# A change to a kernel

A Trainium2 kernel in raw Bass. Each change is traced through the code before it is run; then its result is given, and at the end why.

## The inputs

From the reference program:

~~~python
kernel_name = 'mk_cond_resid_d4_seqx_r8_a8b869'
~~~

The reference program's inputs, by name, type and shape:

~~~text
x: float32 [8, 128, 512]
itok_Bx16_0_63: int32 [8, 16]
itok_B_207_1644: int32 [8]
condB_coeff: float32 [8]
itok_B_2_6: int32 [8]
itok_B_3_7: int32 [8]
mask_Bx4096x4096_ik1: int32 [8, 512, 512]
L0_cond_Wq: float32 [4096, 512]
L0_cond_Wk: float32 [1024, 512]
L0_cond_Wv: float32 [1024, 512]
L0_cond_Wo: float32 [512, 4096]
L0_cond_q_norm_w: float32 [128]
L0_cond_k_norm_w: float32 [128]
L0_cond_k_cache: float32 [64, 32, 8, 128]
L0_cond_v_cache: float32 [64, 32, 8, 128]
L1_cond_W: float32 [512, 512]
L1_cond_b: float32 [512]
L2_cond_W_gate: float32 [1376, 512]
L2_cond_W_up: float32 [1376, 512]
L2_cond_W_down: float32 [512, 1376]
L2_cond_A_gate: float32 [1, 16, 16, 512]
L2_cond_B_gate: float32 [1, 16, 1376, 16]
L2_cond_A_up: float32 [1, 16, 16, 512]
L2_cond_B_up: float32 [1, 16, 1376, 16]
L2_cond_A_down: float32 [1, 16, 16, 1376]
L2_cond_B_down: float32 [1, 16, 512, 16]
L3_cond_weight: float32 [8, 512, 512]
~~~

## The kernel

This version passes the check below. Parts that the changes do not touch are left out, as marked.

~~~python
from contextlib import ExitStack
import numpy as np
import concourse.bass as bass
from concourse import mybir
F32 = mybir.dt.float32
F32R = mybir.dt.float32r
BF16 = mybir.dt.bfloat16
I32 = mybir.dt.int32
U32 = mybir.dt.uint32
ALU = mybir.AluOpType
ACT = mybir.ActivationFunctionType
P = 128
B, S, DM = 8, 128, 512
DC = DM // P
D = 128
HK, G = 8, 4
PAGES, PSIZE, NPP = 64, 32, 16
L = NPP * PSIZE
LC = L // P
KEYS = L + S
KC = KEYS // P
# ... lines 22 to 29 left out
NFREE = 512
# ... lines 31 to 34 left out
PAIRS, QUAD = 2, 4
# ... lines 36 to 42 left out
def three_pass(pe, out, l_hi, l_lo, r_hi, r_lo, first, last):
    pe.matmul(out, l_hi, r_hi, start=first, stop=False)
    pe.matmul(out, l_hi, r_lo, start=False, stop=False)
    return pe.matmul(out, l_lo, r_hi, start=False, stop=last)
# ... lines 47 to 50 left out
def make_identity(nc, pool, ident, step):
    pool.memset(ident, 0.0).then_inc(step, 1)
# ... lines 53 to 55 left out
def attention(nc, x, xT, ints, floats, wq, wkv, wo, k_cache, kT_cache, v_cache, kT_pages, v_pages, ident, xres, wq_raw, shared, dense, loads):
    with ExitStack() as ctx:
        def sb(name, shape, dt=F32):
            return ctx.enter_context(nc.sbuf_tensor("at_" + name, shape, dt))
        def sem(name):
            return ctx.enter_context(nc.semaphore(name))
        ps = ctx.enter_context(nc.psum_tensor("at_ps", [P, 8 * NFREE], F32))
        def bank(n, cols=NFREE):
            return ps[:, n * NFREE:n * NFREE + cols]
        SCORE_PARTS = [(0, KEYS // 2), (KEYS // 2, KEYS)]
# ... lines 66 to 74 stand in the diff
        wo_raw = wq_raw
        wqT_hi = sb("wqT_hi", [P, DC, G * D], F32R)
        wqT_lo = sb("wqT_lo", [P, DC, G * D], F32R)
        wkvT_hi = sb("wkvT_hi", [P, DC, 2 * D], F32R)
        wkvT_lo = sb("wkvT_lo", [P, DC, 2 * D], F32R)
        woT_hi = sb("woT_hi", [P, G, DM], F32R)
        woT_lo = sb("woT_lo", [P, G, DM], F32R)
        cos_kq, sin_kq = (t[:].rearrange("p (b q d) -> p b q d", b=B, q=2) for t in shared[1:3])
# ... lines 83 to 85 left out
        kT_hi = sb("kT_hi", [P, KEYS], F32R)
        kT_lo = sb("kT_lo", [P, KEYS], F32R)
        v_hi = [sb(f"v_hi{j}", [P, KC, D], F32R) for j in range(2)]
        v_lo = [sb(f"v_lo{j}", [P, KC, D], F32R) for j in range(2)]
# ... lines 90 to 94 left out
        u_k = sb("u_k", [P, D])
        w_k = sb("w_k", [P, D])
        k_rot = sb("k_rot", [P, D])
        square = sb("square", [P, G + 1, D], BF16)
        warm = sb("warm", [P, 2, G])
        sumsq = [sb(f"sumsq{j}", [P, G + 1]) for j in range(2)]
        d_eps = sb("d_eps", [P, G])
        minus_half = sb("minus_half", [P, G])
        inv_rms = [sb(f"inv_rms{j}", [P, G + 1]) for j in range(2)]
        scores = [sb(f"scores{j}", [P, KEYS]) for j in range(2)]
        neg_max = sb("neg_max", [P, G])
        row_sum = sb("row_sum", [P, G])
        row_inv = sb("row_inv", [P, G])
# ... lines 108 to 113 stand in the diff
        page_row = sb("page_row", [P, 1])
        page_idx = sb("page_idx", [P, 1], U32)
        ints_sb = sb("ints", [P, 4 * B], I32)
# ... lines 117 to 139 left out
        xT_done = sem("xT_done")
# ... lines 141 to 146 left out
        wo_hi_done = sem("wo_hi_done")
        wo_done = sem("wo_done")
# ... lines 149 to 155 left out
        v_loaded = [sem(f"v_loaded{j}") for j in range(2)]
        q_in_psum = sem("q_in_psum")
        kv_in_psum = sem("kv_in_psum")
# ... lines 159 to 165 stand in the diff
        scale_ready = sem("scale_ready")
        k_scale_ready = sem("k_scale_ready")
        v_hi_done = sem("v_hi_done")
# ... lines 169 to 172 left out
        kn_in_psum = sem("kn_in_psum")
        kn_hi_done = sem("kn_hi_done")
        kn_done = sem("kn_done")
# ... lines 176 to 183 left out
        pT_in_psum = sem("pT_in_psum")
        pT_hi_done = sem("pT_hi_done")
        pT_done = sem("pT_done")
        pv_done = sem("pv_done")
        oT_hi_done = sem("oT_hi_done")
        oT_done = sem("oT_done")
        y_in_psum = sem("y_in_psum")
        y_bank_free = sem("y_bank_free")
# ... lines 192 to 194 left out
        KV_GROUPS, WO_GROUPS = DC // 2, G
        def xT_raw(b):
            return xres[:, b, :].rearrange("p (c s) -> p c s", c=DC)
        def upto(g, b, per, k=0):
            return g * (B * per) + (b * per + k)
        def by_row(g):
            return isinstance(g, int) and g == 0
        def pages_keys(raw):
            return raw[:].rearrange("p c d -> p (c d)").rearrange("p (n c m) -> p c n m", n=NPP, c=LC)
        def in_pages(tile):
# ... lines 205 to 219 stand in the diff
            sp.dma_start(ints_sb[:, 0:2 * B + 1], ints).then_inc(small_loaded, 16)
            sp.dma_start(floats_sb[:, 0:2 * D + HALF + 2 + B], floats).then_inc(small_loaded, 16)
            def load_tokens(b):
                sp.dma_start(xT_raw(b), xT[b].rearrange("p (c s) -> p c s", c=DC)).then_inc(xT_then_x_loaded[b], 16)
            def load_x(b):
                sp.dma_start(xres[:, b, :], x[b]).then_inc(xT_then_x_loaded[b], 16)
# ... lines 226 to 228 left out
            def load_wo(g):
                sp.dma_start(wo_raw[:], wo[bass.ds(g, 1)].rearrange("o p h d -> p (o h) d")).then_inc(wo_loaded, 16)
# ... lines 231 to 236 left out
            sp.wait_ge(xT_done, 2)
            for b in range(2):
                load_x(b)
            def load_keys_values(g, b):
                at = bass.ds(g * (B * NPP) + b * NPP, NPP)
# ... lines 242 to 249 left out
            def group(g, last):
                for b in range(B):
                    g2, b2 = following(*following(g, b))
# ... lines 253 to 287 left out
        def _(pool):
# ... lines 289 to 301 left out
            def stage_pages(g, step):
                if step or not isinstance(g, int) or g:
                    wait_apart(pool, kv_stored, g * 64 + step * 16, pool_passed)
                if step % 2 == 0:
                    pool.tensor_scalar(page_row[:], page_row[:], 1.0, None, ALU.add).then_inc(page_step, 1)
# ... lines 307 to 314 left out
            def rotate_k(g, b):
                pool.wait_ge(k_turned, upto(g, b, 1, 1))
                pool.tensor_tensor(k_rot[:, 0:HALF], u_k[:, 0:HALF], w_k[:, HALF:D], ALU.subtract)
                pool.tensor_tensor(k_rot[:, HALF:D], u_k[:, HALF:D], w_k[:, 0:HALF], ALU.add).then_inc(k_rot_done, 1)
            def rotate_q(g, b):
                pool.wait_ge(q_turned, upto(g, b, 1, 1))
                pool.tensor_tensor(q_rot[:, :, 0:HALF], u_q[:, :, 0:HALF], w_q[:, :, HALF:D], ALU.subtract)
# ... lines 322 to 328 stand in the diff
            def query_scale(g, b):
                j = b % 2
                pool.wait_ge(q_squared, upto(g, b, 1, 1))
                pool.tensor_tensor(inv_rms[j][:, 0:G], sumsq[j][:, 0:G], d_eps[:], ALU.add).then_inc(scale_ready, 1)
                pool.wait_ge(scale_ready, upto(g, b, 2, 1))
                pool.tensor_tensor(inv_rms[j][:, 0:G], inv_rms[j][:, 0:G], minus_half[:], ALU.pow).then_inc(scale_ready, 1)
            def qkv_group(g, n):
                cs = slice(2 * (n - DC), 2 * (n - DC) + 2)
                wait_apart(pool, wkv_hi_done, g * KV_GROUPS + n - DC + 1, pool_passed)
                pool.tensor_tensor(wkvT_lo[:, cs, :], wkv_raw[:, cs, :], wkvT_hi[:, cs, :].bitcast(F32), ALU.subtract).then_inc(wkv_done, 1)
            def wo_group(g, n):
                wait_apart(pool, wo_hi_done, g * WO_GROUPS + n + 1, pool_passed)
                pool.tensor_tensor(woT_lo[:, n, :], wo_raw[:, n, :], woT_hi[:, n, :].bitcast(F32), ALU.subtract).then_inc(wo_done, 1)
            def normalise(g, b, h):
                wait_apart(pool, inv_done, upto(g, b, G, h + 1), pool_passed)
                pool.tensor_scalar(probs[:, h, :], probs[:, h, :], row_inv[:, h:h + 1], 1.0, ALU.mult, ALU.mult).then_inc(probs_done, 1)
            pool.wait_ge(iota_done, 4)
            pool.wait_ge(small_loaded, 32)
            pool.tensor_scalar(kqw_sb[:, 0:D], kqw_sb[:, 0:D], float(np.sqrt(D)), 1.0, ALU.mult, ALU.mult).then_inc(norms_ready, 1)
            pool.tensor_scalar(kqw_sb[:, D:2 * D], kqw_sb[:, D:2 * D], -1.0, 1.0, ALU.mult, ALU.mult).then_inc(norms_ready, 1)
            pool.tensor_scalar(key_idx[:], table_sb, float(HK * PSIZE // LC), block_f, ALU.mult, ALU.add).then_inc(idx_ready, 1)
# ... lines 350 to 352 left out
            pool.tensor_scalar(page_row[:], page_col, float(2 * HK), 1.0, ALU.mult, ALU.add).then_inc(page_step, 1)
            for n in range(KV_GROUPS):
                qkv_group(0, DC + n)
            gather(1, k_rows, k_raw, k_loaded)
            gather(1, v_rows, v_raw, v_loaded)
            pool.wait_ge(page_step, 1)
            rotate_q(0, 0)
# ... lines 360 to 372 stand in the diff
                        pool.wait_ge(kc_in_psum, b + 1)
                        pool.wait_ge(v_cache_done, b + 1)
                        gather(b2, k_rows, k_raw, k_loaded)
# ... lines 376 to 398 stand in the diff
                pool.tensor_scalar(dense.coeff2[:], coeff_sb, 2.0, 1.0, ALU.mult, ALU.mult).then_inc(dense.ready, 1)
                pool.tensor_scalar(dense.minus_coeff[:], coeff_sb, -1.0, 1.0, ALU.mult, ALU.mult).then_inc(dense.ready, 1)
                pool.wait_ge(dense.w_loaded, 16)
                for c in range(DC):
                    at = wq_raw[:, c, c * P:(c + 1) * P]
                    pool.tensor_tensor(at, at, ident[:], ALU.add).then_inc(dense.ready, 1)
# ... lines 405 to 409 left out
        def _(act):
            def tokens(b):
                act.wait_ge(xT_then_x_loaded[b], 16)
                act.activation(xT_hi[:, :, b * S:(b + 1) * S], xT_raw(b), ACT.Copy).then_inc(xT_hi_done, 1)
            def masks(bs):
                for b in bs:
                    act.activation(mask[:, b, 0:L], key_no, ACT.Relu, scale=MASKED, bias=mask_bias[:, b:b + 1]).then_inc(mask_done, 1)
            def hi(out, src, ready, count, done):
                act.wait_ge(ready, count)
                act.activation(out, src, ACT.Copy).then_inc(done, 1)
            def qkv_group(g, n, first=False):
                cs = slice(2 * (n - DC), 2 * (n - DC) + 2)
                out, src = (wqT_hi[:, n, :], wq_raw[:, n, :]) if n < DC else (wkvT_hi[:, cs, :], wkv_raw[:, cs, :])
                if not first:
                    act.wait_ge(q_in_psum if n < DC else kv_in_psum, g * B)
                hi(out, src, wqkv_loaded, g * 32 + 32, wq_hi_done if n < DC else wkv_hi_done)
            def wo_group(g, n):
                if not (isinstance(g, int) and g == 0):
                    act.wait_ge(y_in_psum, g * B)
                hi(woT_hi[:, n, :], wo_raw[:, n, :], wo_loaded, g * 16 + 16, wo_hi_done)
            def cached_values(g, b):
                j = b % 2
                if by_row(g):
                    hi(v_hi[j][:, 0:LC, :], v_raw[j][:], v_loaded[j], (b // 2 + 1) * 16, v_hi_done)
                else:
                    hi(v_hi[j][:, 0:LC, :], v_raw[j][:], vp_loaded[j], g * (B // 2 * 16) + (b // 2 + 1 - B // 2) * 16, v_hi_done)
            def cached_keys(g, b):
                if by_row(g):
                    hi(kT_hi[:, 0:L], bank(KC_BANK), kc_in_psum, b + 1, kc_hi_done)
# ... lines 439 to 452 stand in the diff
            def exps(g, b, h):
                act.wait_ge(scores_done, upto(g, b, G, h + 1))
# ... lines 455 to 465 stand in the diff
            act.activation(warm[:, 0], minus_half[:], ACT.Sin)
            act.wait_ge(mask_bias_done, 1)
            tokens(0)
            masks(range(6))
            for n in (DC, DC + 1, 0, 1, 2, 3):
                qkv_group(0, n, first=True)
            for j, (t, out) in enumerate(((sin_t, sin_kq), (cos_t, cos_kq))):
                act.wait_ge(angles_ready, j + 1)
# ... lines 474 to 524 stand in the diff
            group(HK - 1, True)
        @block.vector
        def _(dve):
            steps = [0]
            def link(ins):
# ... lines 530 to 536 stand in the diff
                angle3 = angle.rearrange("p (b f) -> p b f", b=B)
                link(dve.tensor_scalar(seq_f[:], seq_i, tok_f, None, ALU.add))
                dve.tensor_scalar(mask_bias[:], seq_i, -MASKED, 0.5 * MASKED, ALU.mult, ALU.add).then_inc(mask_bias_done, 1)
                link(dve.tensor_tensor(angle3, seq_f[:].unsqueeze(2).broadcast_to([P, B, HALF]),
                                       invf_sb.unsqueeze(1).broadcast_to([P, B, HALF]), ALU.mult))
# ... lines 542 to 547 left out
                dve.tensor_scalar(cos_t, cos_t, -1.0, float(np.pi / 2), ALU.mult, ALU.add).then_inc(angles_ready, 1)
# ... lines 549 to 556 left out
            def lo(out, src, hi_part, hi_done, count, done):
                dve.wait_ge(hi_done, count)
                dve.tensor_tensor(out, src, hi_part.bitcast(F32), ALU.subtract).then_inc(done, 1)
            def tokens(b):
                at = slice(b * S, (b + 1) * S)
                lo(xT_lo[:, :, at], xT_raw(b), xT_hi[:, :, at], xT_hi_done, b + 1, xT_done)
# ... lines 563 to 570 stand in the diff
            def cached_keys(g, b):
                if by_row(g):
                    lo(kT_lo[:, 0:L], bank(KC_BANK), kT_hi[:, 0:L], kc_hi_done, b + 1, kc_done)
                else:
                    lo(in_pages(kT_lo[:, 0:L]), pages_keys(k_raw[b % 2]), in_pages(kT_hi[:, 0:L]), kc_hi_done, upto(g, b, 1, 1), kc_done)
            def turn_q(g, b, part):
                q3 = bank(project_bank(g, b)).rearrange("p (h d) -> p h d", h=G)
                if part == 0:
                    if by_row(g):
                        dve.wait_ge(tables_ready, b + 1)
                    dve.wait_ge(q_in_psum, upto(g, b, 1, 1))
# ... lines 582 to 596 stand in the diff
                dve.wait_ge(scores_in_psum, upto(g, b, G, h + 1))
                wait_apart(dve, scale_ready, upto(g, b, 2, 2), dve_passed)
                dve.tensor_tensor_reduce(out=scores[h % 2][:], in0=slot(h), in1=mask[:, b, :],
                                         scale=inv_rms[b % 2][:, h:h + 1], scalar=3.0e38, op0=ALU.add, op1=ALU.min,
                                         accum_out=neg_max[:, h:h + 1]).then_inc(scores_done, 1)
# ... lines 602 to 604 left out
            def add_y(g, b):
                at = (b - 1) % B
# ... lines 607 to 619 stand in the diff
            tokens(0)
            for n in range(DC):
                qkv_group(0, n)
            table(0)
            turn_q(0, 0, 0)
# ... lines 625 to 688 stand in the diff
            group(0, True, False)
# ... lines 690 to 698 stand in the diff
        @block.tensor
        def _(pe):
            pe.wait_ge(ident_step, 2)
            def cached_keys(g, b):
                j = b % 2
                pe.wait_ge(k_loaded[j], (b // 2 + 1) * 16)
                for c in range(LC):
                    ins = pe.transpose(bank(KC_BANK)[:, c * P:(c + 1) * P], k_raw[j][:, c, :], ident[:])
                ins.then_inc(kc_in_psum, 1)
            def project_q(g, b, cs, first=False):
                at = slice(b * S, (b + 1) * S)
                if by_row(g):
                    pe.wait_ge(xT_done, b + 1)
                if cs[0] == 0 and not first:
                    pe.wait_ge(qT_done, upto(g, b, 1))
                for c in cs:
                    if b == 0:
                        pe.wait_ge(wq_done, g * DC + c + 1)
                    ins = three_pass(pe, bank(project_bank(g, b)), xT_hi[:, c, at], xT_lo[:, c, at], wqT_hi[:, c, :], wqT_lo[:, c, :], c == 0, c == DC - 1)
                if c == DC - 1:
# ... lines 719 to 733 stand in the diff
                for h in range(G):
                    ins = pe.transpose(bank(Q_BANK)[:, h * S:(h + 1) * S], q_rot[:, h, :], ident[:])
                ins.then_inc(qT_in_psum, 1)
            def score(g, b, h):
# ... lines 738 to 744 left out
                for part, k in enumerate(slice(*p) for p in SCORE_PARTS):
                    if part == 1 and h == 0:
                        pe.wait_ge(kn_done, upto(g, b, 1, 1))
                    ins = three_pass(pe, slot(h)[:, k], qh[:, q], ql[:, q], kT_hi[:, k], kT_lo[:, k], True, True)
                ins.then_inc(scores_in_psum, 1)
# ... lines 750 to 779 stand in the diff
            project_q(0, 0, range(DC), first=True)
            project_kv(0, 0)
# ... lines 782 to 822 stand in the diff
            group(HK - 1, False, True)
            output(HK, 0, range(G))
# ... lines 825 to 827 left out
class DenseWeights:
    def __init__(self, ctx, nc, t, masks, staged):
# ... lines 830 to 833 left out
        self.ready = ctx.enter_context(nc.semaphore("ds_ready"))
        self.mask_loaded = [ctx.enter_context(nc.semaphore(f"ds_mask_loaded{j}")) for j in range(4)]
        self.done = ctx.enter_context(nc.semaphore("ds_weights_done"))
# ... lines 837 to 840 left out
    def weights(self, dve, b, c):
        if b == 0 and c == 0:
            dve.wait_ge(self.ready, 2 + DC)
        if c == 0:
            dve.wait_ge(self.mask_loaded[MASK_TILE[b]], MASK_USE[b] * 16)
        at = self.rows(b)[:, c, :]
        dve.scalar_tensor_tensor(out=at, in0=at.bitcast(I32), scalar=self.coeff2[:, b:b + 1], in1=self.staged[:, c, :],
                                 op0=ALU.mult, op1=ALU.add).then_inc(self.done, 1)
def swiglu_buffers(ctx, nc, shared):
    def sb(name, shape, dt=F32):
        return ctx.enter_context(nc.sbuf_tensor("sw_" + name, shape, dt))
    def sem(name):
        return ctx.enter_context(nc.semaphore("sw_" + name))
# ... lines 854 to 872 left out
class SwigluLoads:
# ... lines 874 to 878 left out
    def weights(self, eng, n):
        e, c, j = self.early, n % FC, n % 3
        eng.dma_start(e["wgu_raw"][j][:], self.t["sw_gu"][c]).then_inc(e["w_loaded"][j], 16)
        eng.dma_start(e["wd_raw"][j][:], self.t["sw_down"][c]).then_inc(e["w_loaded"][j], 16)
# ... lines 883 to 903 left out
def dense_swiglu(nc, ident, xres, staging, shared, dense, bias, sel_in, early, loads, ids, weight, out):
    with ExitStack() as ctx:
        def sb(name, shape, dt=F32):
            return ctx.enter_context(nc.sbuf_tensor("sw_" + name, shape, dt))
        def sem(name):
            return ctx.enter_context(nc.semaphore("sw_" + name))
        ps = ctx.enter_context(nc.psum_tensor("sw_ps", [P, 8, NFREE], F32))
        GATE, UP, DOWN, TD, SIDE = 0, 1, 2, 6, 7
# ... lines 912 to 940 left out
        def x1_parts(b):
            if b < QUAD:
                return x1_hi[b % 2][:].rearrange("p (c s) -> p c s", c=DC), x1_lo[b % 2][:].rearrange("p (c s) -> p c s", c=DC)
            at = slice((b - QUAD) * S, (b - QUAD + 1) * S)
# ... lines 945 to 992 left out
        xT_done = sem("xT_done")
# ... lines 994 to 1028 left out
        Y_BANK = [SIDE, SIDE, SIDE, GATE, SIDE, GATE, UP, SIDE]
# ... lines 1030 to 1093 left out
        def _(pool):
            def diagonal(i):
                pool.wait_ge(w3_loaded[i % 3], 16 * (i // 3) + 16)
                for k in range(DC):
                    at = w3_raw[i % 3][:, k, k * P:(k + 1) * P]
# ... lines 1099 to 1120 left out
        def _(act):
            def hi(out_hi, src, done, scale=1.0):
                act.activation(out_hi, src, ACT.Copy, scale=scale).then_inc(done, 1)
# ... lines 1124 to 1151 left out
            def tokens(b, bank):
                act.wait_ge(x_in_psum, b + 1)
                hi(x_hi[b // QUAD][:, :, (b % QUAD) * S:(b % QUAD + 1) * S], ps[:, bank, :].rearrange("p (c s) -> p c s", c=DC), xT_hi_done)
            def ranks(n, bank):
                act.wait_ge(t_in_psum, n + 1)
                src = ps[:, bank, :].rearrange("p (m s) -> p m s", m=2)
                for i in range(2):
                    q, at = slice(64 * i, 64 * i + 64), slice(i * S, (i + 1) * S)
# ... lines 1160 to 1291 left out
            def lo(out, src, hi_part, hi_done, count, done, scale=None):
                dve.wait_ge(hi_done, count)
                h = hi_part.bitcast(F32)
                if scale is None:
                    dve.tensor_tensor(out, src, h, ALU.subtract).then_inc(done, 1)
                else:
                    dve.scalar_tensor_tensor(out=out, in0=src, scalar=scale, in1=h, op0=ALU.mult, op1=ALU.subtract).then_inc(done, 1)
# ... lines 1299 to 1316 left out
            def tokens(b, bank):
                at = slice((b % QUAD) * S, (b % QUAD + 1) * S)
                lo(x_lo[b // QUAD][:, :, at], ps[:, bank, :].rearrange("p (c s) -> p c s", c=DC), x_hi[b // QUAD][:, :, at], xT_hi_done, b + 1, xT_done)
# ... lines 1320 to 1438 left out
            def tokens(b, bank):
                pe.wait_ge(x2_done, b + 1)
                for c in range(DC):
                    ins = pe.transpose(ps[:, bank, c * S:(c + 1) * S], xres[:, b, c * P:(c + 1) * P], ident[:])
                ins.then_inc(x_in_psum, 1)
# ... lines 1444 to 1584 left out
def stages(nc, t, kT_pages, v_pages, out):
    with ExitStack() as ctx:
        xres = ctx.enter_context(nc.sbuf_tensor("xres", [P, B, DM], F32))
        staging = ctx.enter_context(nc.sbuf_tensor("staging", [P, DC, DM], F32))
        ident = ctx.enter_context(nc.sbuf_tensor("ident", [P, P], F32))
        shared = [ctx.enter_context(nc.sbuf_tensor(f"shared{j}", [P, DC * DM], F32)) for j in range(3)]
        dense = DenseWeights(ctx, nc, t, shared, staging)
# ... lines 1592 to 1606 left out
    both = lambda name: np.stack([take(f"{name}_gate"), take(f"{name}_up")])
# ... lines 1608 to 1651 left out
~~~

## The check

Each version is built for the chip and then run in the instruction-level simulator with its race detector on. The run must end, and the outputs must be finite and agree with the reference within bounds. A version can fail by a data race, a semaphore race, a deadlock, NaN or inf, wrong values, a read of memory that it has not written, or a refusal by the build. The simulator fills memory that was never written with NaN and refuses most reads of bytes that still belong to an earlier tile.

## Change 1, to the kernel above

~~~diff
--- before.py
+++ after.py
@@ -66,9 +66,16 @@
         def slot(h):
             at = 2 * (h % 2) * NFREE + NFREE - SCORE_PARTS[1][0]
             return ps[:, at:at + KEYS]
-        Q_BANK, KV_BANK, O_BANK, Y_BANK = 4, 5, 6, 7
-        PROBS_BANK = [0, 1, 2, 3, 0]
-        KC_BANK = 3
+        Q_BANK, KV_BANK, KC_BANK = 4, 5, 3
+        def o_bank(b):
+            return 7 - b % 2
+        def y_bank(b):
+            return 6 + b % 2
+        def probs_bank(b, c):
+            return [0, 1, 2, y_bank(b), 3][c]
+        def kv_half(b, at, cols):
+            at += KV_BANK * NFREE + (b % 2) * 2 * D
+            return ps[:, at:at + cols]
         xT_hi = sb("xT_hi", [P, DC, B * S], F32R)
         xT_lo = sb("xT_lo", [P, DC, B * S], F32R)
         wkv_raw = sb("wkv_raw", [P, DC, 2 * D])
@@ -108,6 +115,7 @@
         probs = sb("probs", [P, G, KEYS])
         pT_hi = [sb(f"pT_hi{j}", [P, G * S], F32R) for j in range(3)]
         pT_lo = [sb(f"pT_lo{j}", [P, G * S], F32R) for j in range(3)]
+        RING = len(pT_hi)
         oT_hi = sb("oT_hi", [P, G * S], F32R)
         oT_lo = sb("oT_lo", [P, G * S], F32R)
         kv_stage = shared[0]
@@ -159,7 +167,8 @@
         q_turned = sem("q_turned")
         q_squared = sem("q_squared")
         q_rot_done = sem("q_rot_done")
-        kv_read = sem("kv_read")
+        k_squared = sem("k_squared")
+        v_new_hi_done = sem("v_new_hi_done")
         k_turned = sem("k_turned")
         v_new_done = sem("v_new_done")
         k_rot_done = sem("k_rot_done")
@@ -205,15 +214,8 @@
             return tile.rearrange("p (c n m) -> p c n m", c=LC, n=NPP)
         def following(g, b):
             return (g, b + 1) if b + 1 < B else (g + 1, 0)
-        def weight_groups(b, slot, last):
-            groups = {0: {2: [0, 1], 3: [2, 3]}}
-            if not last:
-                groups[B - 2] = {0: [0, 1, 2], 1: [3], 3: [4, 5]}
-            return groups.get(b, {}).get(slot, [])
-        def split_apart(b, n):
-            return b == 0 or n >= DC
         def project_bank(g, b):
-            return Y_BANK if by_row(g) and b == 1 else Q_BANK
+            return o_bank(0) if by_row(g) and b == 1 else Q_BANK
         block = ctx.enter_context(nc.Block())
         @block.sync
         def _(sp):
@@ -322,7 +324,7 @@
                 pool.tensor_tensor(q_rot[:, :, HALF:D], u_q[:, :, HALF:D], w_q[:, :, 0:HALF], ALU.add).then_inc(q_rot_done, 1)
             def key_scale(g, b):
                 j = b % 2
-                pool.wait_ge(kv_read, upto(g, b, 1, 1))
+                pool.wait_ge(k_squared, upto(g, b, 1, 1))
                 pool.tensor_tensor(inv_rms[j][:, G:G + 1], sumsq[j][:, G:G + 1], d_eps[:, 0:1], ALU.add).then_inc(k_scale_ready, 1)
                 pool.wait_ge(k_scale_ready, upto(g, b, 2, 1))
                 pool.tensor_tensor(inv_rms[j][:, G:G + 1], inv_rms[j][:, G:G + 1], minus_half[:, 0:1], ALU.pow).then_inc(k_scale_ready, 1)
@@ -360,13 +362,16 @@
             key_scale(0, 0)
             rotate_k(0, 0)
             query_scale(0, 0)
-            rotate_q(0, 1)
+            key_scale(0, 1)
+            rotate_k(0, 1)
             def group(g, first, last):
                 for b in range(B):
                     g1, b1 = following(g, b)
                     g2, b2 = following(g1, b1)
                     more, more2 = not (last and b == B - 1), not (last and b >= B - 2)
                     by_row = first and b < B - 2
+                    if more:
+                        rotate_q(g1, b1)
                     for h in range(G):
                         normalise(g, b, h)
                     if by_row:
@@ -376,23 +381,20 @@
                         gather(b2, v_rows, v_raw, v_loaded)
                     if more:
                         query_scale(g1, b1)
-                        key_scale(g1, b1)
                     if b == 0:
                         wo_group(g, 0)
-                    if more:
-                        rotate_k(g1, b1)
+                        wo_group(g, 1)
+                    if more2:
+                        key_scale(g2, b2)
+                        rotate_k(g2, b2)
+                    if b == 0:
+                        wo_group(g, 2)
+                        wo_group(g, 3)
                     if not last and 1 <= b < 5:
                         stage_pages(g, b - 1)
-                    if b == 0:
-                        wo_group(g, 1)
-                        wo_group(g, 2)
-                    if b == B - 2 and not last:
+                    if b == B - 3 and not last:
                         qkv_group(g + 1, DC)
                         qkv_group(g + 1, DC + 1)
-                    if more2:
-                        rotate_q(g2, b2)
-                    if b == 0:
-                        wo_group(g, 3)
                     if last and b == 3:
                         prepare_dense()
             def prepare_dense():
@@ -439,14 +441,15 @@
                 else:
                     hi(in_pages(kT_hi[:, 0:L]), pages_keys(k_raw[b % 2]), kT_loaded[b % 2],
                        g * (B // 2 * 16) + (b // 2 + 1 - B // 2) * 16, kc_hi_done)
-            def new_kv(g, b):
+            def key_squares(g, b):
                 j = b % 2
                 act.wait_ge(kv_in_psum, upto(g, b, 1, 1))
-                act.activation(square[:, G, :], bank(KV_BANK, D), ACT.Square, accum_out=sumsq[j][:, G:G + 1])
-                act.activation(v_hi[j][:, LC, :], bank(KV_BANK)[:, D:2 * D], ACT.Copy).then_inc(kv_read, 1)
+                act.activation(square[:, G, :], kv_half(b, 0, D), ACT.Square, accum_out=sumsq[j][:, G:G + 1]).then_inc(k_squared, 1)
+            def new_values(g, b):
+                act.activation(v_hi[b % 2][:, LC, :], kv_half(b, D, D), ACT.Copy).then_inc(v_new_hi_done, 1)
             def squares(g, b):
                 j = b % 2
-                act.wait_ge(q_turned, upto(g, b, 1, 1))
+                act.wait_ge(q_in_psum, upto(g, b, 1, 1))
                 for h in range(G):
                     ins = act.activation(square[:, h, :], bank(project_bank(g, b))[:, h * D:(h + 1) * D], ACT.Square, accum_out=sumsq[j][:, h:h + 1])
                 ins.then_inc(q_squared, 1)
@@ -455,11 +458,11 @@
                 act.activation(probs[:, h, :], scores[h % 2][:], ACT.Exp, bias=neg_max[:, h:h + 1], scale=-1.0,
                                accum_out=row_sum[:, h:h + 1]).then_inc(exp_done, 1)
             def probs_T(g, b, c):
-                if c >= 3:
-                    act.wait_ge(pv_done, upto(g, b, KC, c - 2))
-                hi(pT_hi[c % 3][:], bank(PROBS_BANK[c]), pT_in_psum, upto(g, b, KC, c + 1), pT_hi_done)
+                if c >= RING:
+                    act.wait_ge(pv_done, upto(g, b, KC, c - RING + 1))
+                hi(pT_hi[c % RING][:], bank(probs_bank(b, c)), pT_in_psum, upto(g, b, KC, c + 1), pT_hi_done)
             def new_keys(g, b):
-                hi(kT_hi[:, L:KEYS], bank(KV_BANK, S), kn_in_psum, upto(g, b, 1, 1), kn_hi_done)
+                hi(kT_hi[:, L:KEYS], kv_half(b, 0, S), kn_in_psum, upto(g, b, 1, 1), kn_hi_done)
             def queries(g, b):
                 hi(qT_hi[b % 2][:], bank(Q_BANK), qT_in_psum, upto(g, b, 1, 1), qT_hi_done)
             act.wait_ge(iota_done, 4)
@@ -474,51 +477,61 @@
                 act.activation(out[:, :, 1, HALF:D], t.rearrange("p (b f) -> p b f", b=B), ACT.Sin).then_inc(sincos_ready, 1)
             tokens(1)
             cached_keys(0, 0)
-            new_kv(0, 0)
+            key_squares(0, 0)
+            new_values(0, 0)
             squares(0, 0)
             masks(range(6, 7))
             queries(0, 0)
+            key_squares(0, 1)
             masks(range(7, B))
             new_keys(0, 0)
+            new_values(0, 1)
             act.activation(warm[:, 1], minus_half[:], ACT.Exp)
-            squares(0, 1)
+            tokens(2)
             def group(g, last):
                 for b in range(B):
                     g1, b1 = following(g, b)
                     more, more2 = not (last and b == B - 1), not (last and b >= B - 2)
-                    def weights(slot):
-                        for n in weight_groups(b, slot, last):
-                            if b < 2:
-                                wo_group(g, n)
-                            else:
-                                qkv_group(g + 1, n)
+                    if more:
+                        squares(g1, b1)
+                    if b == B - 2 and not last:
+                        qkv_group(g + 1, 0)
                     for h in range(G):
                         exps(g, b, h)
                     if by_row(g) and b == 0:
                         cached_values(0, 0)
                     if more:
+                        cached_values(g1, b1)
+                    if by_row(g) and b < B - 3:
+                        tokens(b + 3)
+                    if b == 0:
+                        wo_group(g, 0)
+                        wo_group(g, 1)
+                    if more and not by_row(g1):
+                        cached_keys(g1, b1)
+                    if more2:
+                        key_squares(*following(g1, b1))
+                    if more and by_row(g1):
+                        cached_keys(g1, b1)
+                    for c in range(RING):
+                        probs_T(g, b, c)
+                    if more:
                         queries(g1, b1)
-                    if by_row(g) and b < B - 2:
-                        tokens(b + 2)
-                    if more:
-                        cached_keys(g1, b1)
-                    weights(0)
-                    probs_T(g, b, 0)
-                    probs_T(g, b, 1)
-                    weights(1)
-                    if more:
-                        cached_values(g1, b1)
-                        new_kv(g1, b1)
-                    probs_T(g, b, 2)
-                    weights(2)
-                    probs_T(g, b, 3)
-                    probs_T(g, b, 4)
-                    weights(3)
-                    if more:
                         new_keys(g1, b1)
+                    for c in range(RING, KC):
+                        probs_T(g, b, c)
+                    if b == 0:
+                        wo_group(g, 2)
+                        wo_group(g, 3)
+                    if b == B - 3 and not last:
+                        qkv_group(g + 1, DC)
+                        qkv_group(g + 1, DC + 1)
+                    if b == B - 2 and not last:
+                        for n in range(1, DC):
+                            qkv_group(g + 1, n)
+                    hi(oT_hi[:], bank(o_bank(b)), pv_done, upto(g, b, KC, KC), oT_hi_done)
                     if more2:
-                        squares(*following(g1, b1))
-                    hi(oT_hi[:], bank(O_BANK), pv_done, upto(g, b, KC, KC), oT_hi_done)
+                        new_values(*following(g1, b1))
             group(0, False)
             with act.Fori(1, HK - 1) as g:
                 group(g, False)
@@ -530,7 +543,7 @@
                 steps[0] += 1
                 ins.then_inc(table_step, 1)
                 dve.wait_ge(table_step, steps[0])
-            dve.memset(neg_max[:], 0.0).then_inc(y_bank_free, 1)
+            dve.memset(neg_max[:], 0.0)
             dve.wait_ge(iota_done, 4)
             dve.wait_ge(small_loaded, 32)
             def turn_angles():
@@ -563,8 +576,6 @@
             def qkv_group(g, n):
                 out, src, h = (t[:, n, :] for t in (wqT_lo, wq_raw, wqT_hi))
                 lo(out, src, h, wq_hi_done, g * DC + n + 1, wq_done)
-            def wo_group(g, n):
-                lo(woT_lo[:, n, :], wo_raw[:, n, :], woT_hi[:, n, :], wo_hi_done, g * WO_GROUPS + n + 1, wo_done)
             def cached_values(g, b):
                 j = b % 2
                 lo(v_lo[j][:, 0:LC, :], v_raw[j][:], v_hi[j][:, 0:LC, :], v_hi_done, upto(g, b, 1, 1), v_cache_done)
@@ -582,15 +593,15 @@
                     dve.tensor_tensor(u_q[:], q3, cos_kq[:, b, 1:2, :].broadcast_to([P, G, D]), ALU.mult)
                 else:
                     dve.tensor_tensor(w_q[:], q3, sin_kq[:, b, 1:2, :].broadcast_to([P, G, D]), ALU.mult).then_inc(q_turned, 1)
-            def new_kv(g, b):
+            def turn_k(g, b):
+                scale = inv_rms[b % 2][:, G:G + 1]
+                dve.wait_ge(k_scale_ready, upto(g, b, 2, 2))
+                dve.scalar_tensor_tensor(out=u_k[:], in0=kv_half(b, 0, D), scalar=scale, in1=cos_kq[:, b, 0, :], op0=ALU.mult, op1=ALU.mult)
+                dve.scalar_tensor_tensor(out=w_k[:], in0=kv_half(b, 0, D), scalar=scale, in1=sin_kq[:, b, 0, :],
+                                         op0=ALU.mult, op1=ALU.mult).then_inc(k_turned, 1)
+            def new_values(g, b):
                 j = b % 2
-                scale = inv_rms[j][:, G:G + 1]
-                dve.wait_ge(kv_read, upto(g, b, 1, 1))
-                dve.tensor_tensor(v_lo[j][:, LC, :], bank(KV_BANK)[:, D:2 * D], v_hi[j][:, LC, :].bitcast(F32), ALU.subtract).then_inc(v_new_done, 1)
-                dve.wait_ge(k_scale_ready, upto(g, b, 2, 2))
-                dve.scalar_tensor_tensor(out=u_k[:], in0=bank(KV_BANK, D), scalar=scale, in1=cos_kq[:, b, 0, :], op0=ALU.mult, op1=ALU.mult)
-                dve.scalar_tensor_tensor(out=w_k[:], in0=bank(KV_BANK, D), scalar=scale, in1=sin_kq[:, b, 0, :],
-                                         op0=ALU.mult, op1=ALU.mult).then_inc(k_turned, 1)
+                lo(v_lo[j][:, LC, :], kv_half(b, D, D), v_hi[j][:, LC, :], v_new_hi_done, upto(g, b, 1, 1), v_new_done)
             def mask_and_max(g, b, h):
                 if h >= 2:
                     dve.wait_ge(exp_done, upto(g, b, G, h - 1))
@@ -607,13 +618,13 @@
                 if by_row(g) or b == 0:
                     dve.wait_ge(xT_then_x_loaded[at], 32)
                 dve.wait_ge(y_in_psum, upto(g, b, 1))
-                dve.tensor_tensor(xres[:, at, :], bank(Y_BANK), xres[:, at, :], ALU.add).then_inc(y_bank_free, 1)
+                dve.tensor_tensor(xres[:, at, :], bank(y_bank(at)), xres[:, at, :], ALU.add).then_inc(y_bank_free, 1)
             def probs_T(g, b, c):
-                lo(pT_lo[c % 3][:], bank(PROBS_BANK[c]), pT_hi[c % 3][:], pT_hi_done, upto(g, b, KC, c + 1), pT_done)
+                lo(pT_lo[c % RING][:], bank(probs_bank(b, c)), pT_hi[c % RING][:], pT_hi_done, upto(g, b, KC, c + 1), pT_done)
             def new_keys(g, b):
-                lo(kT_lo[:, L:KEYS], bank(KV_BANK, S), kT_hi[:, L:KEYS], kn_hi_done, upto(g, b, 1, 1), kn_done)
+                lo(kT_lo[:, L:KEYS], kv_half(b, 0, S), kT_hi[:, L:KEYS], kn_hi_done, upto(g, b, 1, 1), kn_done)
             def attended(g, b):
-                lo(oT_lo[:], bank(O_BANK), oT_hi[:], oT_hi_done, upto(g, b, 1), oT_done)
+                lo(oT_lo[:], bank(o_bank(b)), oT_hi[:], oT_hi_done, upto(g, b, 1, 1), oT_done)
             def queries(g, b):
                 lo(qT_lo[b % 2][:], bank(Q_BANK), qT_hi[b % 2][:], qT_hi_done, upto(g, b, 1, 1), qT_done)
             turn_angles()
@@ -625,64 +636,63 @@
             turn_q(0, 0, 1)
             tokens(1)
             cached_keys(0, 0)
-            new_kv(0, 0)
+            new_values(0, 0)
+            turn_k(0, 0)
             table(1)
             queries(0, 0)
             new_keys(0, 0)
-            turn_q(0, 1, 0)
-            turn_q(0, 1, 1)
+            turn_k(0, 1)
+            new_values(0, 1)
+            tokens(2)
             dve.wait_ge(mask_done, B)
             def group(g, first, last):
                 for b in range(B):
                     g1, b1 = following(g, b)
                     more, more2 = not (last and b == B - 1), not (last and b >= B - 2)
-                    def weights(slot):
-                        for n in weight_groups(b, slot, last):
-                            if not split_apart(b, n):
-                                if b < 2:
-                                    wo_group(g, n)
-                                else:
-                                    qkv_group(g + 1, n)
+                    if more:
+                        turn_q(g1, b1, 0)
+                        turn_q(g1, b1, 1)
                     mask_and_max(g, b, 0)
                     mask_and_max(g, b, 1)
-                    if not (first and b == 0):
-                        attended(g, b)
                     inverse(g, b, 0)
                     mask_and_max(g, b, 2)
                     inverse(g, b, 1)
                     mask_and_max(g, b, 3)
+                    if b == B - 2 and not last:
+                        qkv_group(g + 1, 0)
                     inverse(g, b, 2)
                     inverse(g, b, 3)
                     if first and b == 0:
                         cached_values(0, 0)
                     if more:
-                        queries(g1, b1)
+                        cached_values(g1, b1)
+                    if not (first and b == 0):
+                        add_y(g, b)
+                    if last and b == B - 1:
+                        dense.weights(dve, 1, 0)
+                    if first and b < B - 3:
+                        tokens(b + 3)
                     if first and b < B - 2:
-                        tokens(b + 2)
                         table(b + 2)
                     if more:
                         cached_keys(g1, b1)
-                    weights(0)
-                    probs_T(g, b, 0)
-                    probs_T(g, b, 1)
-                    weights(1)
-                    if not (first and b == 0):
-                        add_y(g, b)
+                    for c in range(RING):
+                        probs_T(g, b, c)
                     if more:
-                        cached_values(g1, b1)
-                    probs_T(g, b, 2)
-                    if more:
-                        new_kv(g1, b1)
-                    weights(2)
-                    probs_T(g, b, 3)
-                    probs_T(g, b, 4)
-                    weights(3)
+                        queries(g1, b1)
+                        new_keys(g1, b1)
+                    for c in range(RING, KC):
+                        probs_T(g, b, c)
+                    if b == B - 2 and not last:
+                        for n in range(1, DC):
+                            qkv_group(g + 1, n)
                     if more2:
-                        turn_q(*following(g1, b1), 0)
-                    if more:
-                        new_keys(g1, b1)
+                        turn_k(*following(g1, b1))
+                    if last and b == B - 1:
+                        dense.weights(dve, 1, 1)
+                    attended(g, b)
                     if more2:
-                        turn_q(*following(g1, b1), 1)
+                        new_values(*following(g1, b1))
                     if last:
                         for c in {4: (0,), 5: (1,), 6: (2, 3)}.get(b, ()):
                             dense.weights(dve, 0, c)
@@ -690,9 +700,6 @@
             with dve.Fori(1, HK - 1) as g:
                 group(g, False, False)
             group(HK - 1, False, True)
-            dense.weights(dve, 1, 0)
-            dense.weights(dve, 1, 1)
-            attended(HK, 0)
             for b, c in ((1, 2), (1, 3), (2, 0), (2, 1)):
                 dense.weights(dve, b, c)
             add_y(HK, 0)
@@ -719,15 +726,18 @@
                     ins.then_inc(q_in_psum, 1)
             def project_kv(g, b):
                 at = slice(b * S, (b + 1) * S)
+                if by_row(g):
+                    pe.wait_ge(xT_done, b + 1)
                 if b == 0:
                     pe.wait_ge(wkv_done, g * KV_GROUPS + KV_GROUPS)
+                if not by_row(g) or b >= 2:
+                    pe.wait_ge(v_new_done, upto(g, b, 1, -1))
                 for c in range(DC):
-                    ins = three_pass(pe, bank(KV_BANK, 2 * D), xT_hi[:, c, at], xT_lo[:, c, at], wkvT_hi[:, c, :], wkvT_lo[:, c, :], c == 0, c == DC - 1)
+                    ins = three_pass(pe, kv_half(b, 0, 2 * D), xT_hi[:, c, at], xT_lo[:, c, at], wkvT_hi[:, c, :], wkvT_lo[:, c, :], c == 0, c == DC - 1)
                 ins.then_inc(kv_in_psum, 1)
             def new_keys(g, b):
                 pe.wait_ge(k_rot_done, upto(g, b, 1, 1))
-                pe.wait_ge(v_new_done, upto(g, b, 1, 1))
-                pe.transpose(bank(KV_BANK, S), k_rot[:], ident[:]).then_inc(kn_in_psum, 1)
+                pe.transpose(kv_half(b, 0, S), k_rot[:], ident[:]).then_inc(kn_in_psum, 1)
             def queries(g, b):
                 pe.wait_ge(q_rot_done, upto(g, b, 1, 1))
                 pe.wait_ge(q_squared, upto(g, b, 1, 1))
@@ -750,30 +760,29 @@
             def probs_T(g, b, c):
                 if c == 0:
                     pe.wait_ge(probs_done, upto(g, b, G, G))
-                if c == KC_BANK and by_row(g) and b + 1 < B:
+                if c == KC - 1 and by_row(g) and b + 1 < B:
                     pe.wait_ge(kc_done, b + 2)
-                if c == KC - 1:
-                    pe.wait_ge(pT_done, upto(g, b, KC, 1))
                 for h in range(G):
-                    ins = pe.transpose(bank(PROBS_BANK[c])[:, h * S:(h + 1) * S], probs[:, h, c * P:(c + 1) * P], ident[:])
+                    ins = pe.transpose(bank(probs_bank(b, c))[:, h * S:(h + 1) * S], probs[:, h, c * P:(c + 1) * P], ident[:])
                 ins.then_inc(pT_in_psum, 1)
             def times_v(g, b, c, first):
                 j = b % 2
                 if c == 0:
                     pe.wait_ge(v_cache_done, upto(g, b, 1, 1))
                     if not (first and b == 0):
-                        pe.wait_ge(oT_done, upto(g, b, 1))
+                        pe.wait_ge(y_bank_free, upto(g, b, 1))
+                if c == LC:
+                    pe.wait_ge(v_new_done, upto(g, b, 1, 1))
                 pe.wait_ge(pT_done, upto(g, b, KC, c + 1))
-                three_pass(pe, bank(O_BANK), v_hi[j][:, c, :], v_lo[j][:, c, :], pT_hi[c % 3][:], pT_lo[c % 3][:], c == 0, c == KC - 1).then_inc(pv_done, 1)
+                three_pass(pe, bank(o_bank(b)), v_hi[j][:, c, :], v_lo[j][:, c, :], pT_hi[c % RING][:], pT_lo[c % RING][:], c == 0, c == KC - 1).then_inc(pv_done, 1)
             def output(g, b, hs):
                 if hs[0] == 0:
-                    pe.wait_ge(y_bank_free, upto(g, b, 1))
                     pe.wait_ge(oT_done, upto(g, b, 1))
                 for h in hs:
                     if b == 1:
                         pe.wait_ge(wo_done, g * WO_GROUPS + h + 1)
                     q = slice(h * S, (h + 1) * S)
-                    ins = three_pass(pe, bank(Y_BANK), oT_hi[:, q], oT_lo[:, q], woT_hi[:, h, :], woT_lo[:, h, :], h == 0, h == G - 1)
+                    ins = three_pass(pe, bank(y_bank((b - 1) % B)), oT_hi[:, q], oT_lo[:, q], woT_hi[:, h, :], woT_lo[:, h, :], h == 0, h == G - 1)
                 if h == G - 1:
                     ins.then_inc(y_in_psum, 1)
             cached_keys(0, 0)
@@ -782,41 +791,36 @@
             project_q(0, 1, range(2), first=True)
             queries(0, 0)
             project_q(0, 1, range(2, DC), first=True)
+            project_kv(0, 1)
             new_keys(0, 0)
             def group(g, first, last):
                 for b in range(B):
                     g1, b1 = following(g, b)
                     more, more2 = not (last and b == B - 1), not (last and b >= B - 2)
-                    def project_ahead(cs):
-                        if more2:
-                            project_q(*following(g1, b1), cs)
-                    score(g, b, 0)
-                    score(g, b, 1)
-                    if more:
-                        queries(g1, b1)
-                    score(g, b, 2)
-                    score(g, b, 3)
+                    for h in range(G):
+                        score(g, b, h)
                     if not (first and b == 0):
                         output(g, b, range(G))
-                    if more:
-                        project_kv(g1, b1)
+                    if more2:
+                        project_kv(*following(g1, b1))
                     if more and by_row(g1):
                         pe.wait_ge(scores_done, upto(g, b, G, G))
                         cached_keys(g1, b1)
-                    for c in range(3):
+                    for c in range(RING):
                         probs_T(g, b, c)
-                    project_ahead(range(2))
-                    times_v(g, b, 0, first)
-                    times_v(g, b, 1, first)
-                    probs_T(g, b, 3)
-                    probs_T(g, b, 4)
-                    project_ahead(range(2, 3))
-                    times_v(g, b, 2, first)
-                    project_ahead(range(3, 4))
                     if more:
+                        queries(g1, b1)
                         new_keys(g1, b1)
-                    times_v(g, b, 3, first)
-                    times_v(g, b, 4, first)
+                    for c in range(RING, KC):
+                        probs_T(g, b, c)
+                    for c in range(RING):
+                        times_v(g, b, c, first)
+                    if more2:
+                        project_q(*following(g1, b1), range(1))
+                    for c in range(RING, KC):
+                        times_v(g, b, c, first)
+                    if more2:
+                        project_q(*following(g1, b1), range(1, DC))
             group(0, True, False)
             with pe.Fori(1, HK - 1) as g:
                 group(g, False, False)
~~~

### Trace

1. Hunks in order.
 - Banks: `o_bank(b)=7-b%2`, `y_bank(b)=6+b%2`, `probs_bank` c=3 in `y_bank(b)` and c=4 in bank 3; `kv_half` puts even and odd tokens in columns 0..255 and 256..511 of bank 5.
 - `RING`=3 replaces the literal 3.
 - Semaphores: `kv_read` becomes `k_squared` and `v_new_hi_done`.
 - `weight_groups` and `split_apart` go; first-row q of b=1 goes to bank 7.
 - Pool: `rotate_q` moves to the next iteration, key scale and rotation run two tokens ahead, and wo/wkv groups are reordered.
 - ACT: `new_kv` is split; `squares` waits on `q_in_psum` instead of `q_turned`; tokens run three ahead; the group is reordered.
 - DVE: the `y_bank_free` seed goes; `turn_k` and `new_values` are split; `turn_q` moves to the start of the next iteration; dense weights (1,0) and (1,1) move into b=7.
 - PE: `project_kv` runs two ahead; waits change in `project_kv`, `new_keys`, `probs_T`, `times_v` and `output`; the group is reordered.

2. Banks 6 and 7: is each reuse ordered? At b=1, `output` writes y(0) to bank 6, last used by probs c=3 of b=0; `times_v(0,3)` already waited for its `pT_done`. Probs c=3 of b=1 uses bank 7, which held o(0); `output` waited `oT_done`>=1 first. `times_v(1)` overwrites bank 6 after `y_bank_free`>=1, made by `add_y(0,1)`. At g=1, b=0 it needs 8: seven adds in g=0 and the one of this iteration. Dropping the seed fits.

3. Bank 7 also holds q(0,1). `times_v(0,0)` overwrites it after PE `queries(0,1)`, which waits `q_rot_done`>=2 and `q_squared`>=2, so both readers have finished.

4. KV bytes. `project_kv(b+2)` overwrites token b's half: its wait `upto(g,b,1,-1)` is 1 for token 2, meaning `new_values(0)` finished, and `score(0)` waited `kn_done`>=1 for the key columns. For (1,0) it is 7, covering token 6 of the same half. Byte reuse is ordered.

5. Ring and operands. ACT c=3 waits `pv_done`>=1 and c=4 waits 2. PE issues transposes 3 and 4 before `times_v(0)`, while ACT and DVE finish 0..2 first; no cycle. `times_v` c=4 now has its own `v_new_done` wait, which replaces the one removed from `new_keys`. `u_k` is rewritten by `turn_k(b+2)` only after DVE `new_keys(b+1)`, which follows `k_rot_done`.

6. Weight order. At b=5, ACT waits `kv_in_psum`>=8(g+1); PE has projected token 7 in that iteration. At b=6, `q_in_psum`>=8(g+1) was met by token 7's projection in b=5. DVE makes wq group 0 before `project_q(g+1,0,range(1))`, and groups 1..3 after the probs. No cycle appears. Tokens: the preamble reaches 2 and b=0..4 make 3..7, so `project_kv(2)` at b=0 has `xT_done`>=3.

7. Rotary tables. Does `turn_k` still come after a table wait? `turn_q` holds it: `if by_row(g): dve.wait_ge(tables_ready, b + 1)`. `turn_k` reads `cos_kq[:, b, 0, :]` and `sin_kq[:, b, 0, :]` and waits only `k_scale_ready`. Previously `turn_q(0,1,0)`, with wait 2, preceded the key turn of token 1. Now the DVE preamble is `table(1)`, `queries(0,0)`, `new_keys(0,0)`, `turn_k(0,1)`; `turn_q(0,1)` comes later in the group. The body of `table` is left out, but a DVE wait after a DVE call to `table` suggests that it does not wait for its own last write.

8. Could a chain through other engines order `table(1)` before `turn_k(0,1)`? `k_scale_ready`>=4 comes from Pool, which waits `k_squared`>=2 from ACT, which waits `kv_in_psum`>=2 from PE. PE's `project_kv(0,1)` follows waits on `xT_done`, `q_rot_done`>=1 and `q_squared`>=1, whose DVE increments precede `table(1)`. `kn_hi_done` comes through `k_rot_done`>=1 from `turn_k(0,0)`, also before `table(1)`. No printed wait covers it. The Trainium skill's Vector engine page says the drain does not make a same-engine read-after-write safe without a semaphore, and this code's own `link` waits agree. In the loop, `table(b+2)` is covered: DVE's c=3 waits on ACT, which waits on `pv_done`, which follows later DVE `pT_done` increments.

9. Bank 4. ACT `squares` and DVE `turn_q` both wait only for `q_in_psum`, and both read that bank. The removed `q_turned` wait was what separated them. At iteration b both are the first work on their queues for token b+1, so they can overlap. The Trainium skill's PSUM page says ScalarE and VectorE reading one bank and quadrant at once collide, reads against reads included.

10. Bank 5 across halves. In the preamble, PE runs `project_kv(0,1)` after `q_squared`>=1. That orders ACT's reads of token 0, but not DVE `turn_k(0,0)`, which reads columns 0..127 once Pool's `key_scale` is ready. PE writes columns 256..511 of the same bank meanwhile; disjoint columns do not prevent a collision. In the loop, ACT `key_squares(b+2)` reads one half while PE `new_keys(b+1)` may write the other: PE's intervening waits for probs and queries depend on ACT work before `key_squares`, and none requires `k_squared`(b+2).

11. Could `project_kv(b+2)` also meet DVE `new_values(b+1)`? The slot reuse waits of `score` are left out, so this place stays open and is not needed.

12. Dense weights at b=7 wait on `mask_loaded`; the loader's conditions are left out. The final counts fit: 64 `oT_done` for `output(HK,0)` and 64 `y_in_psum` for `add_y(HK,0)`.

13. Weighing. Semaphore counts and slot bytes close, so a deadlock or wrong value is not seen. What remains is missing order: the bank 4 readers, bank 5 shared by PE and the readers of the other half, and `turn_k(0,1)` reading tables without `tables_ready`>=2. The bank 4 pair for token 0 is met earliest, already in the preamble, and the others follow there. All are unordered accesses, so the race detector should stop this version. The doubt is whether it counts by bank and what the unseen `table` body does.

Verdict before the run: it fails with a data race (chance of passing: 22 in 100).

### Result

The version failed with a data race.

~~~text
PsumBankConflict: PSUM bank conflict (core 0): Activation READ(at_ps) and the earlier DVE READ(at_ps) both use PSUM bank 4, partitions 0-31, and nothing orders them: the earlier instruction is DVE instruction #21 and engine Activation is only synchronized with DVE instructions through #17.
Prior Instruction I-2573 : DVE TensorTensor out=[dt.float32@at_w_q_set:[[512, 128], [1, 512]]] in=[dt.float32@at_ps_set+2048:[[4096, 128], [1, 512]], dt.float32@shared2_set+128:[[2048, 128], [0, 4], [1, 128]]] op=AluOpType.mult  update:S[q_turned]++1
Current Instruction I-1344 : ACT Activation wait:S[q_in_psum]>=1 out=[dt.bfloat16@at_square_set:[[640, 128], [1, 128]], dt.float32@at_sumsq0_set:[[5, 128], [1, 1]]] in=[dt.float32@at_ps_set+2048:[[4096, 128], [1, 128]], 0, 1, 0] func=ActivationFunctionType.Square 
~~~

## Trying a fix

Step 9 names this fault: DVE I-2573 and Activation I-1344 read bank 4, the latter waiting only `q_in_psum`>=1. Restore `q_turned`. Steps 7 and 10 need `tables_ready` in `turn_k` and one order over bank 5, including ACT `new_values` against DVE `turn_k`.

~~~diff
--- before.py
+++ after.py
@@ -447,8 +447,9 @@
                 act.activation(square[:, G, :], kv_half(b, 0, D), ACT.Square, accum_out=sumsq[j][:, G:G + 1]).then_inc(k_squared, 1)
             def new_values(g, b):
+                act.wait_ge(k_turned, upto(g, b, 1, 1))
                 act.activation(v_hi[b % 2][:, LC, :], kv_half(b, D, D), ACT.Copy).then_inc(v_new_hi_done, 1)
             def squares(g, b):
                 j = b % 2
-                act.wait_ge(q_in_psum, upto(g, b, 1, 1))
+                act.wait_ge(q_turned, upto(g, b, 1, 1))
                 for h in range(G):
                     ins = act.activation(square[:, h, :], bank(project_bank(g, b))[:, h * D:(h + 1) * D], ACT.Square, accum_out=sumsq[j][:, h:h + 1])
@@ -596,4 +597,6 @@
             def turn_k(g, b):
                 scale = inv_rms[b % 2][:, G:G + 1]
+                if by_row(g):
+                    dve.wait_ge(tables_ready, b + 1)
                 dve.wait_ge(k_scale_ready, upto(g, b, 2, 2))
                 dve.scalar_tensor_tensor(out=u_k[:], in0=kv_half(b, 0, D), scalar=scale, in1=cos_kq[:, b, 0, :], op0=ALU.mult, op1=ALU.mult)
@@ -637,6 +640,6 @@
             tokens(1)
             cached_keys(0, 0)
+            turn_k(0, 0)
             new_values(0, 0)
-            turn_k(0, 0)
             table(1)
             queries(0, 0)
@@ -731,6 +734,6 @@
                 if b == 0:
                     pe.wait_ge(wkv_done, g * KV_GROUPS + KV_GROUPS)
-                if not by_row(g) or b >= 2:
-                    pe.wait_ge(v_new_done, upto(g, b, 1, -1))
+                if not by_row(g) or b >= 1:
+                    pe.wait_ge(v_new_done, upto(g, b, 1))
                 for c in range(DC):
                     ins = three_pass(pe, kv_half(b, 0, 2 * D), xT_hi[:, c, at], xT_lo[:, c, at], wkvT_hi[:, c, :], wkvT_lo[:, c, :], c == 0, c == DC - 1)
@@ -793,4 +796,5 @@
             project_q(0, 1, range(2, DC), first=True)
             project_kv(0, 1)
+            pe.wait_ge(k_squared, 2)
             new_keys(0, 0)
             def group(g, first, last):
@@ -811,4 +815,6 @@
                     if more:
                         queries(g1, b1)
+                        if more2:
+                            pe.wait_ge(k_squared, upto(*following(g1, b1), 1, 1))
                         new_keys(g1, b1)
                     for c in range(RING, KC):
~~~

Bank 4 goes DVE `turn_q`, ACT `squares`, PE `queries`. Bank 5 becomes one chain: project, key squares, key transpose, its ACT and DVE reads, `turn_k`, ACT values, DVE values, next project. Swapping the DVE preamble keeps the `k_turned` wait from closing a cycle, and `more2` keeps the last `k_squared` count reachable. The left-out loader waits and dense mask loads could still hide a deadlock or race, but every printed count closes, so a pass is more likely than not. Chance of passing: 72 in 100.

The patched version passed the check.

The run confirms that the patched version passes; the version was not run on a chip. The patch cures the bank 4 fault and keeps key work two tokens ahead. It gives up overlaps, among them ACT `squares` beside `turn_q`, ACT `new_values` beside `turn_k`, and, in the preamble, `project_kv(0,1)` beside DVE `new_values(0,0)`. The `tables_ready` and bank 5 hunks were never run alone, so neither is shown to be needed. That the unprinted loader waits could deadlock was not borne out.

## Why change 1 failed

The deciding rule is in the message and in the Trainium skill's PSUM page: accesses of two engines to one bank and quadrant must be ordered, reads against reads included. Before the change, `act.wait_ge(q_turned, upto(g, b, 1, 1))` ordered ACT `squares` after DVE `turn_q`, because that increment sits on the second of the two DVE reads.

A chip would be exposed too: the page measured ScalarE-read against VectorE-read on one bank and quadrant raising `PSUM_COLLISION`, with readers mostly getting wrong data. Whether this pair overlaps in time on a chip was not run.

The trace in hindsight. The forecast was right, and step 9 decided it; step 13 correctly put token 0 first.

Step 8 is false in "q_rot_done>=1 and q_squared>=1, whose DVE increments precede": Pool increments `q_rot_done` and ACT `q_squared`; of the three semaphores it lists, DVE increments `xT_done`. The chain still ends before `table(1)`. Step 9's claim that both "wait only for" `q_in_psum` is not exact: in the first row `turn_q` also waits on `tables_ready`, as step 7 quotes. That wait binds DVE alone, so the conflict stands.

Steps 7 and 8 rest on the unprinted body of `table`. The patched version gives `turn_k` its own `tables_ready` wait, but no run tested whether it was needed.

The failing run stopped before step 10's bank 5 pairs and step 11's doubt could show. The patched version orders them: `new_keys` follows a `k_squared` wait wherever a later token is projected, and `project_kv` waits for the previous token's `v_new_done`. Its order of ACT `new_values` after DVE `turn_k` closes one more bank 5 pair, which step 10 does not list.

To carry over. When a reader's wait moves from another reader's completion to the producer's semaphore, check whether both engines now read the same PSUM bank and quadrant unordered, since two reads there also conflict.
